# A change to a kernel

A Trainium2 kernel in raw Bass. Each change is traced through the code before it is run; then its result is given, and at the end why.

## The inputs

From the reference program:

~~~python
kernel_name = 'mk_xattn_ffn_d1_seqx_r4_336b1c'
~~~

The reference program's inputs, by name, type and shape:

~~~text
x: float32 [8, 256, 256]
ctx_1024: float32 [8, 256, 256]
L0_xattn_W_q: float32 [256, 256]
L0_xattn_W_k: float32 [256, 256]
L0_xattn_W_v: float32 [256, 256]
L0_xattn_b_v: float32 [256]
L0_xattn_W_o: float32 [256, 256]
L0_xattn_b_o: float32 [256]
L0_ffn_wg: float32 [256, 8]
L0_ffn_w1: float32 [8, 256, 1024]
L0_ffn_b1: float32 [8, 1024]
L0_ffn_w2: float32 [8, 1024, 256]
L0_ffn_b2: float32 [8, 256]
~~~

## The kernel

This version passes the check below. Parts that the changes do not touch are left out, as marked.

~~~python
import struct
from contextlib import ExitStack
import concourse.bass as bass
from concourse import mybir
P = 128
F32 = mybir.dt.float32
F32R = mybir.dt.float32r
BF16 = mybir.dt.bfloat16
I32 = mybir.dt.int32
U32 = mybir.dt.uint32
ALU = mybir.AluOpType
ACT = mybir.ActivationFunctionType
AX_X = mybir.AxisListType.X
HEADS = 16
HD = 16
HPG = 4
GROUPS = HEADS // HPG
VW = 32
PARTS = P // HD
ROWS = P - 2
EPS = 1e-5
MASKED = -1e38
UNITS = 3 * GROUPS
EXPERTS = 8
TOPK = 2
BUFS = 3
Q_PARTS = "hhhmml"
K_PARTS = "hmlhmh"
ONES = struct.unpack("<f", b"\x80\x3f" * 2)[0]
def wait_alone(eng, started, semaphore, value):
    if not isinstance(value, int):
        value = eng.to_reg(value)
    eng.wait_ge(started, 1)
    eng.wait_ge(semaphore, value)
def attention(nc, sem, sb, persist, x, ctx_in, Wq, Wk, Wv, bv, Wo, bo, wg, w1, b1, w2, b2, xn_rows, out):
    B, S, D = x.shape
    x_all, ident, dl_all, expert_all, ps = (persist[k] for k in ("x_all", "ident", "dl_all", "expert_all", "ps"))
    raw1, raw2, b1_sb, b2_bc = (persist[k] for k in ("raw1", "raw2", "b1_sb", "b2_bc"))
    tri, onesb, carry = (persist[k] for k in ("tri", "onesb", "carry"))
    iota_e, iota_s, iota_g, iota_k, iota_p = (persist[k] for k in ("iota_e", "iota_s", "iota_g", "iota_k", "iota_p"))
    started = persist["started"]
    weights_loaded, biases_loaded = persist["weights_loaded"], persist["biases_loaded"]
    max_bank = [ps[:, 0, :], ps[:, 1, :]]
    prob_score = ps[:, 3:6, :].rearrange("p a b -> p (a b)")
    value_bank = ps[:, 7, :]
    bank = [ps[:, 2, :], ps[:, 6, :]]
    w_raw = sb("w_raw", [P, 4, 2, D], F32)
    w_hi = sb("w_hi", [P, 4, 2, D], F32R)
    w_lo = sb("w_lo", [P, 4, 2, D], F32R)
    bv_bc = sb("bv_bc", [P, D], F32)
    bo_bc = sb("bo_bc", [P, D], F32)
    wg_sb = sb("wg_sb", [P, 2, EXPERTS], F32)
    identb = sb("identb", [P, P], BF16)
    mask0 = sb("mask0", [P, HPG, P], BF16)
    mask1 = sb("mask1", [P, 2, P], BF16)
    half = sb("half", [P, 2], F32)
    c_sb = sb("c_sb", [P, 2, S], F32)
    xn = sb("xn", [P, 2, D], F32)
    st1 = sb("st1", [P, 2, 6], F32)
    mv1 = sb("mv1", [P, 2, 2], F32)
    ve1 = sb("ve1", [P, 2, 2], F32)
    rs1 = sb("rs1", [P, 2, 2], F32)
    st2 = sb("st2", [P, 2, 6], F32)
    mv2 = sb("mv2", [P, 2, 2], F32)
    ve2 = sb("ve2", [P, 2, 2], F32)
    rs2 = sb("rs2", [P, 2, 2], F32)
    xT_hi = sb("xT_hi", [P, 2, S], F32R)
    xT_lo = sb("xT_lo", [P, 2, S], F32R)
    cT_hi = sb("cT_hi", [P, 2, S], F32R)
    cT_lo = sb("cT_lo", [P, 2, S], F32R)
    q_part = {c: sb(f"q_{c}", [P, 2, S], BF16) for c in "hml"}
    k_part = {c: sb(f"k_{c}", [P, 2, S], BF16) for c in "hml"}
    q_rest = sb("q_rest", [P, 2, S], F32)
    k_rest = sb("k_rest", [P, 2, S], F32)
    Qs = [sb(f"Qs{b}", [P, HEADS, S], BF16) for b in range(BUFS)]
    Ks = [sb(f"Ks{b}", [P, HEADS, S], BF16) for b in range(BUFS)]
    V = [sb(f"V{q}", [P, 2, HEADS, VW], F32) for q in range(2)]
    nm = sb("nm", [P, 2, HEADS], F32)
    nm_s = sb("nm_s", [P, 2, 2, HEADS], BF16)
    nmT = sb("nmT", [2 * HEADS, S], BF16)
    PT = [sb(f"PT{g}", [P, HPG * (S + P)], F32) for g in range(2)]
    OT = sb("OT", [P, GROUPS, S], F32)
    rec = sb("rec", [P, 2, HEADS], F32)
    attn = sb("attn", [P, 2, HEADS, HD], F32)
    aT_hi = sb("aT_hi", [P, 2, S], F32R)
    aT_lo = sb("aT_lo", [P, 2, S], F32R)
    x2n = sb("x2n", [P, 2, D], F32)
    x2T = sb("x2T", [P, 2, S], F32)
    lg = sb("lg", [P, 2, EXPERTS], F32)
    top8 = sb("top8", [P, 2, 8], F32)
    idx8 = sb("idx8", [P, 2, 8], U32)
    x0_loaded, x_loaded = sem("x0_loaded"), sem("x_loaded")
    ctx_loaded = sem("ctx_loaded")
    wqkvo_loaded = [sem(f"w{n}_loaded") for n in "qkvo"]
    small_loaded = sem("small_loaded")
    const_tmp, const_ready, ones_ready, v_padded = sem("const_tmp"), sem("const_ready"), sem("ones_ready"), sem("v_padded")
    w_hi_ready, w_lo_ready = sem("w_hi_ready"), sem("w_lo_ready")
    ln1_stats, ln1_pow, xn_ready, xbo_ready = sem("ln1_stats"), sem("ln1_pow"), sem("xn_ready"), sem("xbo_ready")
    tx_done = sem("tx_done")
    xT_hi_ready, xT_lo_ready = sem("xT_hi_ready"), sem("xT_lo_ready")
    cT_hi_ready, cT_lo_ready = sem("cT_hi_ready"), sem("cT_lo_ready")
    q_done, k_done, v_done = sem("q_done"), sem("k_done"), sem("v_done")
    q_h_ready, q_rest_ready, q_m_ready, q_l_ready = (sem(f"q_{n}_ready") for n in ("h", "rest", "m", "l"))
    k_h_ready, k_rest_ready, k_m_ready, k_l_ready = (sem(f"k_{n}_ready") for n in ("h", "rest", "m", "l"))
    v_ready = sem("v_ready")
    q_stacked, k_stacked, max_stacked = sem("q_stacked"), sem("k_stacked"), sem("max_stacked")
    q_zeroed = [sem(f"q_zeroed{b}") for b in range(BUFS)]
    k_filled = [sem(f"k_filled{b}") for b in range(BUFS)]
    a_done, max_done, nm_ready, nmT_done, nmT_ready = (sem(n) for n in ("a_done", "max_done", "nm_ready", "nmT_done", "nmT_ready"))
    b_done, exp_done, mask_done, av_done, ot_ready = (sem(n) for n in ("b_done", "exp_done", "mask_done", "av_done", "ot_ready"))
    ott_done, rec_ready, norm_done = sem("ott_done"), sem("rec_ready"), sem("norm_done")
# ... lines 112 to 119 left out
    def steps(step):
        for s in range(-2, B + 1):
            step(s)
    def proj_part(s):
        return s + 2 < B
    def max_part(s):
        return -1 <= s < B - 1
    def score_part(s):
        return 0 <= s < B
    def out_part(s):
        return s >= 1
    def max_unit(u):
        g, part = divmod(u, 3)
        return (1, HPG * g + 2 * part, 2) if part < 2 else (0, HPG * g, HPG)
    def first(s, n):
        return s < n
    def weight(n, which):
        return which[:, n].rearrange("p a b -> p (a b)")
    block = nc.Block()
    with block:
        @block.sync
        def _(sp):
# ... lines 142 to 148 left out
            def stack(dst, parts, which, src, done):
                for part, c in enumerate(parts):
                    if c == which:
                        rows = dst[part::PARTS, :, :]
                        sp.dma_start(rows.rearrange("d (h f) t -> d h (f t)", f=2),
                                     src[:, :, :].rearrange("p f t -> p (f t)")).then_inc(done, 16)
            def step(s):
                to = (s + 2) % BUFS
                if proj_part(s) and s + 3 < B:
                    sp.wait_ge(cT_lo_ready, s + 3)
                    sp.dma_start(c_sb[:, :, :], ctx_tiles[s + 3]).then_inc(ctx_loaded, 16)
                if proj_part(s):
                    if s + 2 < BUFS:
                        sp.wait_ge(q_zeroed[to], 1)
                        sp.wait_ge(k_filled[to], 1)
                    else:
                        sp.wait_ge(b_done, GROUPS * s)
                    sp.wait_ge(q_h_ready, s + 3)
# ... lines 167 to 180 left out
                    sp.dma_start(out_tiles[s - 1], x_all[:, bass.ds(2 * (s - 1), 2), :]).then_inc(x2_stored, 16)
            steps(step)
            sp.wait_ge(x2n_stored, 16 * (B + 1))
            sp.wait_ge(x2_stored, 16 * B)
        @block.gpsimd
        def _(pool):
            pool.dma_start(bv_bc[:, :], bv.rearrange("(a n) -> a n", a=1).broadcast_to([P, D])).then_inc(small_loaded, 16)
            pool.dma_start(bo_bc[:, :], bo.rearrange("(a n) -> a n", a=1).broadcast_to([P, D])).then_inc(small_loaded, 16)
            pool.dma_start(wg_sb[:, :, :], wg.rearrange("(k p) e -> p k e", p=P)).then_inc(small_loaded, 16)
            pool.memset(ident[:, :], 1.0).then_inc(const_tmp, 1)
            pool.wait_ge(const_tmp, 1)
            pool.affine_select(ident[:, :], ident[:, :], [[-1, P]], ALU.is_equal, 0.0, base=0, channel_multiplier=1).then_inc(const_ready, 1)
            def buffer_constants(q):
                pool.memset(V[q][:, :, :, HD:], 0.0).then_inc(v_padded, 1)
                pool.wait_ge(v_padded, q + 1)
                pool.memset(V[q][:, :, :, HD:HD + 1], 1.0).then_inc(ones_ready, 1)
            def fill_keys(b):
                pool.memset(Ks[b][:, :, :].rearrange("p h t -> p (h t)").bitcast(F32), ONES).then_inc(k_filled[b], 1)
            def zero_queries(b):
                pool.memset(Qs[b][:, :, :].rearrange("p h t -> p (h t)").bitcast(F32), 0.0).then_inc(q_zeroed[b], 1)
            def split_rest(rest, part, rest_ready, m_ready, l_ready, stacked, n):
                pool.wait_ge(rest_ready, n + 1)
                if n >= 1:
                    pool.wait_ge(stacked, 96 * n)
                pool.tensor_copy(part["m"][:, :, :].rearrange("p a b -> p (a b)"), rest[:, :, :].rearrange("p a b -> p (a b)")).then_inc(m_ready, 1)
                pool.wait_ge(m_ready, n + 1)
                pool.tensor_tensor(part["l"][:, :, :].rearrange("p a b -> p (a b)"), rest[:, :, :].rearrange("p a b -> p (a b)"),
                                   part["m"][:, :, :].rearrange("p a b -> p (a b)"), ALU.subtract).then_inc(l_ready, 1)
            def mask_constants():
                pool.memset(identb[:, :], 1.0).then_inc(const_tmp, 1)
                pool.memset(mask0[:, :, :], 0.0).then_inc(const_tmp, 1)
                pool.memset(mask1[:, :, :], 0.0).then_inc(const_tmp, 1)
                pool.wait_ge(const_tmp, 4)
                pool.affine_select(identb[:, :], identb[:, :], [[-1, P]], ALU.is_equal, 0.0, base=0, channel_multiplier=1).then_inc(const_ready, 1)
                pool.affine_select(mask1[:, :, :], mask1[:, :, :], [[0, 2], [-1, P]], ALU.is_gt, MASKED, base=0, channel_multiplier=1).then_inc(const_ready, 1)
                pool.affine_select(mask0[:, :, :], mask0[:, :, :], [[0, HPG], [-1, P]], ALU.is_gt, MASKED, base=0, channel_multiplier=1).then_inc(const_tmp, 1)
                pool.wait_ge(const_tmp, 5)
                pool.memset(mask0[0:1, :, 0:1], 0.0).then_inc(const_ready, 1)
            def routing_constants():
                exact = dict(allow_small_or_imprecise_dtypes=True)
                pool.memset(tri[:, :], -1.0).then_inc(const_tmp, 1)
                pool.memset(onesb[:, :], 1.0).then_inc(const_tmp, 1)
                pool.memset(carry[:, :, :], 1.0).then_inc(const_tmp, 1)
                pool.iota(iota_e[:, :], [[1, EXPERTS]], base=0, channel_multiplier=0, **exact).then_inc(const_tmp, 1)
                pool.iota(iota_s[:, :], [[1, P]], base=0, channel_multiplier=0, **exact).then_inc(const_tmp, 1)
                pool.iota(iota_g[:, :], [[1, iota_g.shape[1]]], base=0, channel_multiplier=0, **exact).then_inc(const_tmp, 1)
                pool.iota(iota_k[:, :], [[1, iota_k.shape[1]]], base=1, channel_multiplier=0, **exact).then_inc(const_tmp, 1)
                pool.iota(iota_p[:, :], [[1, 1]], base=0, channel_multiplier=1, **exact).then_inc(const_tmp, 1)
                pool.wait_ge(const_tmp, 8)
                pool.affine_select(tri[:, :], tri[:, :], [[-1, P]], ALU.is_ge, 0.0, base=0, channel_multiplier=1).then_inc(const_tmp, 1)
                pool.memset(carry[:, :, 0:1], 0.0).then_inc(const_tmp, 1)
            def powers(n, stats, mv, ve, rs, done):
                wait_alone(pool, started, stats, 4 * n + 4)
                pool.tensor_scalar(ve[:, 0, :], mv[:, :, 1], EPS, None, ALU.add).then_inc(done, 1)
                pool.tensor_scalar(ve[:, 1, :], mv[:, :, 0], -1.0, None, ALU.mult).then_inc(done, 1)
                wait_alone(pool, started, done, 4 * n + 2)
                pool.tensor_tensor(rs[:, 0, :], ve[:, 0, :], half[:, :], ALU.pow).then_inc(done, 1)
                wait_alone(pool, started, done, 4 * n + 3)
                pool.tensor_tensor(rs[:, 1, :], ve[:, 1, :], rs[:, 0, :], ALU.mult).then_inc(done, 1)
            def norm_powers(n):
                powers(n, ln1_stats, mv1, ve1, rs1, ln1_pow)
            def add_bias(n):
                pool.wait_ge(xn_ready, 2 * (n + 1))
                if first(n, 1):
                    pool.wait_ge(small_loaded, 48)
                xs = x_all[:, bass.ds(2 * n, 2), :]
                pool.tensor_tensor(xs, xs, bo_bc[:, :].unsqueeze(1).broadcast_to([P, 2, D]), ALU.add).then_inc(xbo_ready, 1)
            def mask(s, g):
                wait_alone(pool, started, exp_done, GROUPS * s + g + 1)
                p0 = PT[g % 2][:, 0:HPG * S].rearrange("p (h i) -> p h i", h=HPG)
                p1 = PT[g % 2][:, HPG * S:].rearrange("p (h i) -> p h i", h=HPG)
                pool.affine_select(p0[:, :, 0:1], p0[:, :, 0:1], [[0, HPG], [0, 1]], ALU.is_ge, 0.0, base=0, channel_multiplier=-1)
                pool.affine_select(p0[:, :, 1:P], p0[:, :, 1:P], [[0, HPG], [1, P - 1]], ALU.is_gt, 0.0, base=1, channel_multiplier=-1).then_inc(mask_done, 1)
                pool.affine_select(p1, p1, [[0, HPG], [1, P]], ALU.is_gt, 0.0, base=0, channel_multiplier=-1).then_inc(mask_done, 1)
            def split_context(s):
                pool.wait_ge(cT_hi_ready, s + 3)
                if s > -2:
                    pool.wait_ge(v_done, s + 2)
                pool.tensor_tensor(cT_lo[:, :, :].rearrange("p a b -> p (a b)"), c_sb[:, :, :].rearrange("p a b -> p (a b)"),
                                   cT_hi[:, :, :].rearrange("p a b -> p (a b)").bitcast(F32), ALU.subtract).then_inc(cT_lo_ready, 1)
            def split_queries(s):
                split_rest(q_rest, q_part, q_rest_ready, q_m_ready, q_l_ready, q_stacked, s + 2)
            def split_keys(s):
                split_rest(k_rest, k_part, k_rest_ready, k_m_ready, k_l_ready, k_stacked, s + 2)
            def step(s):
# ... lines 266 to 280 left out
                if out_part(s):
                    powers(s - 1, ln2_stats, mv2, ve2, rs2, ln2_pow)
                if score_part(s) and not B - 3 < s < B:
                    mask(s, 1)
                if s == -1:
                    norm_powers(2)
                if proj_part(s) and s > -2:
                    split_queries(s)
                    split_keys(s)
                if score_part(s):
                    mask(s, 2)
                if proj_part(s) and s != -1 and s + 3 < B:
                    norm_powers(s + 3)
                if s == -2:
# ... lines 295 to 303 left out
            steps(step)
            pool.wait_ge(const_tmp, 15)
        @block.scalar
        def _(act):
            def prefetch(n):
                e = n // 2
                if n % 2 == 0:
                    act.dma_start(raw1[e][:, :, :, :], w1[e].rearrange("(k p) c j -> p k c j", p=P)).then_inc(weights_loaded[e], 16)
                    act.dma_start(b1_sb[e][:, :], b1[e].rearrange("(p c) -> p c", p=P)).then_inc(biases_loaded[e], 16)
                else:
                    act.dma_start(raw2[e][:, :, :], w2[e].rearrange("(p c) m -> p c m", p=P)).then_inc(weights_loaded[e], 16)
                    act.dma_start(b2_bc[e][:, :], b2[e:e + 1, :].broadcast_to([P, D])).then_inc(biases_loaded[e], 16)
            def round_weights(n):
                act.wait_ge(wqkvo_loaded[n], 16)
                act.activation(weight(n, w_hi), weight(n, w_raw), ACT.Copy).then_inc(w_hi_ready, 1)
            def round_bank(dst, src):
                return act.activation(dst[:, :, :].rearrange("p a b -> p (a b)"), src, ACT.Copy)
            def normalise(dst, n, mean_scale, done):
                for t in range(2):
                    x_tile = x_all[:, bass.ds(2 * n + t, 1), :].rearrange("p a m -> p (a m)")
                    act.activation(dst[:, t, :], x_tile, ACT.Identity, bias=mean_scale[:, 1, t:t + 1],
                                   scale=mean_scale[:, 0, t:t + 1]).then_inc(done, 1)
            def norm_x(n):
                wait_alone(act, started, ln1_pow, 4 * (n + 1))
                if not first(n, 1):
                    wait_alone(act, started, tx_done, n)
                normalise(xn, n, rs1, xn_ready)
            def exp(s, g):
                act.wait_ge(b_done, GROUPS * s + g + 1)
                if g >= 2:
                    act.wait_ge(av_done, GROUPS * s + g - 1)
                elif not first(s, 1):
                    act.wait_ge(av_done, GROUPS * (s - 1) + g + 3)
                act.activation(PT[g % 2][:, :], prob_score, ACT.Exp, scale=float(HD) ** -0.5).then_inc(exp_done, 1)
            def values(s, n):
                act.wait_ge(av_done, GROUPS * s + 2 * n + 2)
                if not first(s, 1):
                    act.wait_ge(ott_done, 2 * s)
                act.activation(OT[:, 2 * n:2 * n + 2, :].rearrange("p a b -> p (a b)"), value_bank, ACT.Copy).then_inc(ot_ready, 1)
            def round_attention(s):
                act.wait_ge(at_done, s)
                round_bank(aT_hi, bank[1]).then_inc(aT_hi_ready, 1)
            def round_x(s):
                act.wait_ge(tx_done, s + 3)
                if not first(s, -1):
                    act.wait_ge(q_done, s + 2)
                round_bank(xT_hi, bank[0]).then_inc(xT_hi_ready, 1)
            def round_context(s):
                act.wait_ge(ctx_loaded, 16 * (s + 3))
                if not first(s, -1):
                    act.wait_ge(v_done, s + 2)
                round_bank(cT_hi, c_sb[:, :, :].rearrange("p a b -> p (a b)")).then_inc(cT_hi_ready, 1)
            def round_queries(s):
                act.wait_ge(q_done, s + 3)
                if not first(s, -1):
                    act.wait_ge(q_stacked, 96 * (s + 2))
                round_bank(q_part["h"], bank[1]).then_inc(q_h_ready, 1)
            def round_keys(s):
                act.wait_ge(k_done, s + 3)
                if not first(s, -1):
                    act.wait_ge(k_stacked, 96 * (s + 2))
                round_bank(k_part["h"], bank[0]).then_inc(k_h_ready, 1)
            def normalise_x2(s):
                act.wait_ge(ln2_pow, 4 * s)
                act.wait_ge(x2n_stored, 16 * s)
                normalise(x2n, s - 1, rs2, x2n_ready)
            def copy_x2(s):
                act.wait_ge(x2t_done, s)
                round_bank(x2T, bank[1]).then_inc(x2T_ready, 1)
            def copy_maxima(s):
                act.wait_ge(nmT_done, s + 2)
                if not first(s, 0):
                    act.wait_ge(max_stacked, 16 * (s + 1))
                act.activation(nmT[:, :], bank[1][0:2 * HEADS, 0:S], ACT.Copy).then_inc(nmT_ready, 1)
                wait_alone(act, started, nmT_ready, s + 2)
                act.dma_start(Qs[(s + 1) % BUFS][ROWS:ROWS + 2, :, :], nmT[:, :]).then_inc(max_stacked, 16)
            def step(s):
                if s == -1:
# ... lines 382 to 387 left out
                elif B - 3 < s < B:
# ... lines 389 to 406 left out
                    prefetch(s - (B - 2) + 2)
                else:
                    if proj_part(s):
                        round_context(s)
# ... lines 411 to 414 left out
                    if score_part(s):
                        exp(s, 0)
                        exp(s, 1)
                    if first(s, -1):
                        round_weights(2)
                    if proj_part(s):
# ... lines 421 to 423 left out
                    if proj_part(s):
                        round_keys(s)
                    if first(s, -1):
                        round_weights(3)
                    if out_part(s):
# ... lines 429 to 447 left out
        def _(dve):
            dve.memset(half[:, :], -0.5).then_inc(started, 1)
            dve.memset(x2n[:, :, :], 0.0).then_inc(x2n_stored, 16)
            def norm_stats(tiles, st, mv, stats, n):
                for t in range(2):
                    dve.bn_stats(st[:, t, :], tiles[:, t, :]).then_inc(stats, 1)
                wait_alone(dve, started, stats, 4 * n + 2)
                for t in range(2):
                    dve.bn_aggr(mv[:, t, :], st[:, t, :]).then_inc(stats, 1)
            def split_weights(n):
                dve.wait_ge(w_hi_ready, n + 1)
                dve.tensor_tensor(weight(n, w_lo), weight(n, w_raw), weight(n, w_hi).bitcast(F32), ALU.subtract).then_inc(w_lo_ready, 1)
            def split_lo(lo, hi, src, hi_ready, n, done):
                dve.wait_ge(hi_ready, n)
                dve.tensor_tensor(lo[:, :, :].rearrange("p a b -> p (a b)"), src,
                                  hi[:, :, :].rearrange("p a b -> p (a b)").bitcast(F32), ALU.subtract).then_inc(done, 1)
            def rest(dst, src, h, h_ready, l_ready, n, done):
                dve.wait_ge(h_ready, n + 1)
                if n >= 1:
                    dve.wait_ge(l_ready, n)
                dve.tensor_tensor(dst[:, :, :].rearrange("p a b -> p (a b)"), src,
                                  h[:, :, :].rearrange("p a b -> p (a b)"), ALU.subtract).then_inc(done, 1)
            def top_two(n):
                wait_alone(dve, started, lg_ready, n + 1)
                for t in range(2):
                    dve.max(top8[:, t, :], lg[:, t, :]).then_inc(top_ready, 1)
                wait_alone(dve, started, top_ready, 4 * n + 2)
                for t in range(2):
                    dve.max_index(idx8[:, t, :], top8[:, t, :], lg[:, t, :]).then_inc(top_ready, 1)
                dve.tensor_tensor(dl_all[:, bass.ds(2 * n, 2)], top8[:, :, 1], top8[:, :, 0], ALU.subtract).then_inc(top_used, 1)
                dve.wait_ge(top_ready, 4 * n + 4)
                for k in range(TOPK):
                    dve.tensor_copy(expert_all[:, k, bass.ds(2 * n, 2)], idx8[:, :, k]).then_inc(top_used, 1)
            def maxima(s, pair):
                for u in (2 * pair, 2 * pair + 1):
                    dve.wait_ge(a_done, UNITS * (s + 1) + u + 1)
                    if u == 0 and not first(s, 0):
                        dve.wait_ge(nm_ready, 2 * (s + 1))
                    tile, h, count = max_unit(u)
                    dve.tensor_reduce(nm[:, tile, h:h + count], max_bank[u % 2].rearrange("p (h j) -> p h j", h=count),
                                      AX_X, ALU.max, negate=True).then_inc(max_done, 1)
            def normalise(s, t):
                dve.wait_ge(ott_done, 2 * (s - 1) + t + 1)
                heads = bank[1 - t].rearrange("p (h c) -> p h c", c=VW)
                dve.reciprocal(rec[:, t, :], heads[:, :, HD]).then_inc(rec_ready, 1)
                dve.wait_ge(rec_ready, 2 * (s - 1) + t + 1)
                dve.tensor_tensor(attn[:, t], heads[:, :, 0:HD], rec[:, t, :].unsqueeze(2).broadcast_to([P, HEADS, HD]),
                                  ALU.mult).then_inc(norm_done, 1)
            def add_value_bias(s):
                dve.wait_ge(v_done, s + 2)
                if first(s, 1):
                    dve.wait_ge(ones_ready, s + 2)
                    dve.wait_ge(small_loaded, 48)
                dve.tensor_tensor(V[(s + 1) % 2][:, :, :, 0:HD],
                                  bank[0].rearrange("p (t h d) -> p t h d", t=2, h=HEADS),
                                  bv_bc[:, :].rearrange("p (h d) -> p h d", h=HEADS).unsqueeze(1).broadcast_to([P, 2, HEADS, HD]),
                                  ALU.add).then_inc(v_ready, 1)
            def add_output(s):
                x2 = x_all[:, bass.ds(2 * (s - 1), 2), :]
                dve.wait_ge(op_done, s)
                dve.wait_ge(xbo_ready, s)
                dve.tensor_tensor(x2, bank[1].rearrange("p (t m) -> p t m", t=2), x2, ALU.add).then_inc(x2_ready, 1)
                wait_alone(dve, started, x2_ready, s)
                norm_stats(x2, st2, mv2, ln2_stats, s - 1)
            def next_stats(s):
                if first(s, -1):
                    dve.wait_ge(x_loaded, 16)
                dve.wait_ge(xn_ready, 2 * (s + 3))
                norm_stats(x_all[:, bass.ds(2 * (s + 3), 2), :], st1, mv1, ln1_stats, s + 3)
            def logits(s):
                dve.wait_ge(rt_done, s)
                dve.tensor_copy(lg[:, :, :], bank[0][:, 0:2 * EXPERTS].rearrange("p (t e) -> p t e", t=2)).then_inc(lg_ready, 1)
                top_two(s - 1)
            def split_maxima(s):
                dve.wait_ge(max_done, UNITS * (s + 2))
                if not first(s, 0):
                    dve.wait_ge(nmT_done, s + 1)
                dve.tensor_copy(nm_s[:, :, 0, :], nm[:, :, :]).then_inc(nm_ready, 1)
                dve.wait_ge(nm_ready, 2 * (s + 1) + 1)
                dve.tensor_tensor(nm_s[:, :, 1, :], nm[:, :, :], nm_s[:, :, 0, :], ALU.subtract).then_inc(nm_ready, 1)
            def split_x(s):
                split_lo(xT_lo, xT_hi, bank[0], xT_hi_ready, s + 3, xT_lo_ready)
            def split_queries(s):
                rest(q_rest, bank[1], q_part["h"], q_h_ready, q_l_ready, s + 2, q_rest_ready)
            def split_keys(s):
                rest(k_rest, bank[0], k_part["h"], k_h_ready, k_l_ready, s + 2, k_rest_ready)
            def split_attention(s):
                split_lo(aT_lo, aT_hi, bank[1], aT_hi_ready, s, aT_lo_ready)
            def step(s):
                if first(s, -1):
                    dve.wait_ge(x0_loaded, 16)
                    norm_stats(x_all[:, 0:2, :], st1, mv1, ln1_stats, 0)
# ... lines 540 to 552 left out
                elif B - 3 < s < B:
# ... lines 554 to 572 left out
                    if out_part(s):
                        logits(s)
                else:
                    if max_part(s):
                        add_value_bias(s)
# ... lines 578 to 587 left out
                    if max_part(s):
                        maxima(s, 1)
                    if first(s, -1):
                        split_weights(2)
                    if proj_part(s):
                        split_queries(s)
                    if proj_part(s) and not first(s, -1) and not (s + 3 >= B):
                        next_stats(s)
                    if proj_part(s):
                        split_keys(s)
                    if first(s, -1):
                        next_stats(s)
                        split_weights(3)
                    if max_part(s):
                        maxima(s, 2)
                        maxima(s, 3)
                    if out_part(s):
                        logits(s)
                    if max_part(s):
                        maxima(s, 4)
                        maxima(s, 5)
                        split_maxima(s)
            steps(step)
            dve.wait_ge(top_used, 3 * B)
        @block.tensor
        def _(pe):
            def a_scores(s, pair):
                Q, K = Qs[(s + 1) % BUFS], Ks[(s + 1) % BUFS]
                for u in (2 * pair, 2 * pair + 1):
                    if u == 0:
                        pe.wait_ge(q_stacked, 96 * (s + 2))
                        pe.wait_ge(k_stacked, 96 * (s + 2))
                        if first(s, 0):
                            pe.wait_ge(const_ready, 4)
                    if not (first(s, 0) and u < 2):
                        pe.wait_ge(max_done, UNITS * (s + 1) + u - 1)
                    tile, h0, count = max_unit(u)
                    width = (tile + 1) * P
                    for h in range(count):
                        pe.matmul(max_bank[u % 2][:, h * width:(h + 1) * width], Q[0:ROWS, h0 + h, tile * P:(tile + 1) * P],
                                  K[0:ROWS, h0 + h, 0:width], start=(h == 0), stop=False, skip_group_check=True)
                    diag = max_bank[u % 2].rearrange("p (h j) -> p h j", h=count)[:, :, tile * P:]
                    pe.matmul(diag, identb[:, :], mask1[:, :, :] if tile else mask0[:, :, :],
                              start=False, stop=True, skip_group_check=True).then_inc(a_done, 1)
            def b_scores(s, g):
                if g == 0:
                    pe.wait_ge(max_stacked, 16 * (s + 1))
                if not (first(s, 1) and g == 0):
                    pe.wait_ge(exp_done, GROUPS * s + g)
                for hh in range(HPG):
                    h = HPG * g + hh
                    pe.matmul(prob_score[:, hh * S:(hh + 1) * S], Ks[s % BUFS][:, h, 0:P], Qs[s % BUFS][:, h, :], start=True, stop=True)
                for hh in range(HPG):
                    h = HPG * g + hh
                    last = pe.matmul(prob_score[:, HPG * S + hh * P:HPG * S + (hh + 1) * P], Ks[s % BUFS][:, h, P:S], Qs[s % BUFS][:, h, P:S],
                                     start=True, stop=True)
                last.then_inc(b_done, 1)
            def values(s, g):
                pe.wait_ge(mask_done, 2 * (GROUPS * s + g + 1))
                if g == 0:
                    pe.wait_ge(v_ready, s + 1)
                    if not first(s, 1):
                        pe.wait_ge(ot_ready, 2 * s)
                if g == 2:
                    pe.wait_ge(ot_ready, 2 * s + 1)
                for hh in range(HPG):
                    h = HPG * g + hh
                    out = value_bank[VW * hh:VW * hh + VW, (g % 2) * S:(g % 2) * S + S]
                    pe.matmul(out, V[s % 2][:, 0, h, :], PT[g % 2][:, hh * S:(hh + 1) * S], start=True, stop=False)
                    last = pe.matmul(out[:, P:S], V[s % 2][:, 1, h, :], PT[g % 2][:, HPG * S + hh * P:HPG * S + (hh + 1) * P],
                                     start=False, stop=True)
                last.then_inc(av_done, 1)
            def turn_values(s, t):
                if t == 0:
                    pe.wait_ge(ot_ready, 2 * s)
                    if not (s > B - 1):
                        pe.wait_ge(nmT_ready, s + 1)
                elif max_part(s):
                    pe.wait_ge(v_ready, s + 2)
                elif not score_part(s):
                    pe.wait_ge(lg_ready, s - 1)
                for g in range(GROUPS):
                    last = pe.transpose(bank[1 - t][:, g * P:(g + 1) * P], OT[:, g, t * P:(t + 1) * P], ident[:, :])
                last.then_inc(ott_done, 1)
            def turn(to, tile, done):
                for k in range(2):
                    for t in range(2):
                        last = pe.transpose(to[:, k * S + t * P:k * S + (t + 1) * P], tile(t)[:, k * P:(k + 1) * P], ident[:, :])
                last.then_inc(done, 1)
            def turn_x(s):
                pe.wait_ge(xn_ready, 2 * (s + 3))
                if out_part(s):
                    pe.wait_ge(norm_done, 2 * s)
                elif max_part(s):
                    pe.wait_ge(v_ready, s + 2)
                else:
                    pe.wait_ge(const_ready, 1)
                turn(bank[0], lambda t: xn[:, t, :], tx_done)
            def turn_attention(s):
                pe.wait_ge(norm_done, 2 * s)
                turn(bank[1], lambda t: attn[:, t].rearrange("p h d -> p (h d)"), at_done)
            def turn_x2(s):
                pe.wait_ge(x2n_ready, 2 * s)
                if proj_part(s):
                    pe.wait_ge(q_rest_ready, s + 3)
                turn(bank[1], lambda t: x2n[:, t, :], x2t_done)
            def turn_maxima(s):
                pe.wait_ge(nm_ready, 2 * (s + 2))
                if out_part(s):
                    pe.wait_ge(lg_ready, s)
                elif score_part(s):
                    pe.wait_ge(k_rest_ready, s + 3)
                else:
                    pe.wait_ge(k_rest_ready, s + 2)
                for t in range(2):
                    last = pe.matmul(bank[1][0:2 * HEADS, t * P:(t + 1) * P], nm_s[:, t].rearrange("p a h -> p (a h)"), identb[:, :],
                                     start=True, stop=True)
                last.then_inc(nmT_done, 1)
            def project_turned(to, n, hi, lo, done):
                for f in range(2):
                    m = 0
                    for k in range(2):
                        for w, a in ((w_hi, hi), (w_lo, hi), (w_hi, lo)):
                            m += 1
                            last = pe.matmul(to[:, f * S:(f + 1) * S], w[:, n, k, f * P:(f + 1) * P], a[:, k, :],
                                             start=(m == 1), stop=(m == 6))
                last.then_inc(done, 1)
            def project(to, n, hi, lo, done):
                for t in range(2):
                    m = 0
                    for k in range(2):
                        for a, w in ((hi, w_hi), (lo, w_hi), (hi, w_lo)):
                            m += 1
                            last = pe.matmul(to[:, t * D:(t + 1) * D], a[:, k, t * P:(t + 1) * P], w[:, n, k, :],
                                             start=(m == 1), stop=(m == 6))
                last.then_inc(done, 1)
            def queries(s):
                pe.wait_ge(xT_lo_ready, s + 3)
                if first(s, -1):
                    pe.wait_ge(w_lo_ready, 1)
                elif out_part(s):
                    pe.wait_ge(x2_ready, s)
                elif first(s, 0):
                    pe.wait_ge(nmT_ready, s + 2)
                else:
                    pe.wait_ge(q_rest_ready, s + 2)
                project_turned(bank[1], 0, xT_hi, xT_lo, q_done)
            def keys(s):
                pe.wait_ge(cT_lo_ready, s + 3)
                if first(s, -1):
                    pe.wait_ge(w_lo_ready, 2)
                project_turned(bank[0], 1, cT_hi, cT_lo, k_done)
            def project_values(s):
                if first(s, 1):
                    pe.wait_ge(k_rest_ready, s + 2)
                    pe.wait_ge(w_lo_ready, 4)
                project(bank[0], 2, cT_hi, cT_lo, v_done)
            def outputs(s):
                pe.wait_ge(aT_lo_ready, s)
                project(bank[1], 3, aT_hi, aT_lo, op_done)
            def router(s):
                pe.wait_ge(x2T_ready, s)
                if first(s, 2):
                    pe.wait_ge(small_loaded, 48)
                if proj_part(s):
# ... lines 753 to 755 left out
                for t in range(2):
                    for k in range(2):
                        last = pe.matmul(bank[0][:, t * EXPERTS:(t + 1) * EXPERTS], x2T[:, k, t * P:(t + 1) * P],
                                         wg_sb[:, k, :], start=(k == 0), stop=(k == 1))
                last.then_inc(rt_done, 1)
            def step(s):
                if s == -1:
# ... lines 763 to 863 left out
def experts(nc, sem, sb, persist, out, w1, b1, w2, b2, xn_rows):
    E, D, C, _ = w1.shape
    T = xn_rows.shape[0]
    TILES = T // P
    KT = TOPK * TILES
    CAP = TOPK * T // E
    ST = CAP // P
    SLOTS = E * ST
# ... lines 872 to 877 left out
    base = sb("base", [P, E, KT], F32)
# ... lines 879 to 909 left out
    Y = [sb(f"Y{q}", [P, ST, D], F32) for q in range(2)]
# ... lines 911 to 925 left out
    def half_of(small, spare, e, c):
        if e < E - 1 or c < 4:
            return small[c % 4][:, :]
        return spare[:, (c - 4) // 2, 4 * (c % 2):4 * (c % 2) + 4, :].rearrange("p c j -> p (c j)")
    def h_hi_of(e, c):
        return half_of(h_hi, w1_hi[0], e, c)
    def h_lo_of(e, c):
        return half_of(h_lo, w1_lo[0], e, c)
    out_rows = out.rearrange("b s m -> (b s) m")
    def steps(step):
        def run(eng):
            step(0, 0, 0)
            step(1, 1, 0)
            for e in range(2, E - 2):
                step(e, e % 2, e // 2)
            step(E - 2, 0, E // 2 - 1)
            step(E - 1, 1, E // 2 - 1)
        return run
    def static(e, n):
        return isinstance(e, int) and e >= n
    block = nc.Block()
    with block:
        @block.sync
        def _(sp):
            def step(e, q, it):
                if static(e, E - 2):
                    return
                sp.wait_ge(wh_ready, 4 * (e + 1))
                wait_alone(sp, started, wl_ready, 4 * (e + 1))
                wait_alone(sp, started, xt_done, e + 1)
                sp.dma_start(raw1[q][:, :, :, :], w1[e + 2].rearrange("(k p) c j -> p k c j", p=P)).then_inc(weights_loaded[q], 16)
                sp.dma_start(raw2[q][:, :, :], w2[e + 2].rearrange("(p c) m -> p c m", p=P)).then_inc(weights_loaded[q], 16)
                wait_alone(sp, started, hr_ready, C * (e + 1))
                sp.dma_start(b1_sb[q][:, :], b1[e + 2].rearrange("(p c) -> p c", p=P)).then_inc(biases_loaded[q], 16)
                wait_alone(sp, started, biased, 2 * (e + 1))
                sp.dma_start(b2_bc[q][:, :], b2[bass.ds(e + 2, 1), :].broadcast_to([P, D])).then_inc(biases_loaded[q], 16)
# ... lines 962 to 965 left out
        def _(pool):
            def gather(e, q):
                wait_alone(pool, started, gidx_ready, e + 1)
                if not (isinstance(e, int) and e < 2):
                    wait_alone(pool, started, xt_done, e - 1)
                for j in range(ST):
                    pool.indirect_dma_start(Xg[q][:, j, :], None, xn_rows[:, :],
                                            bass.IndirectOffsetOnAxis(ap=gather_idx[q][:, j:j + 1], axis=0)).then_inc(gathered[q][j], 16)
            def step(e, q, it):
                if not static(e, E - 2):
                    gather(e + 2, q)
                pool.wait_ge(sidx_ready, e + 1)
                if not (isinstance(e, int) and e < 1):
                    wait_alone(pool, started, scattered[1 - q], 16 * ST * (it + q))
                for j in range(ST):
                    wait_alone(pool, started, y_ready, ST * e + j + 1)
                    pool.indirect_dma_start(out_rows[:, :], bass.IndirectOffsetOnAxis(ap=scatter_idx[q][:, j:j + 1], axis=0),
                                            Y[q][:, j, :], None, bounds_check=T - 1, oob_is_err=False, compute_op=ALU.add).then_inc(scattered[q], 16)
            pool.wait_ge(placed_b, 1)
            pool.tensor_tensor(in_tile[:, :, 1, :], eq[:, :, :], iota_k[:, :].unsqueeze(2).broadcast_to([P, KT, SLOTS]), ALU.mult).then_inc(placed_k, 1)
# ... lines 986 to 994 left out
            def split_weights(e, q, it):
                act.wait_ge(weights_loaded[q], 32 * (it + 1))
                if not (isinstance(e, int) and e < 2):
                    act.wait_ge(f2_part, C * (e - 1))
                for k in range(2):
                    act.activation(w1_hi[q][:, k], raw1[q][:, k], ACT.Copy).then_inc(wh_ready, 1)
                for k in range(2):
                    act.activation(w2_hi[q][:, 4 * k:4 * k + 4], raw2[q][:, 4 * k:4 * k + 4], ACT.Copy).then_inc(wh_ready, 1)
            def turn_rows(e, q):
                act.wait_ge(xt_done, e + 1)
                if not (isinstance(e, int) and e < 2):
                    act.wait_ge(h_done, C * (e - 1))
                for k in range(2):
                    act.activation(XT_hi[q][:, k, :], xt_bank[:, k, :], ACT.Copy).then_inc(xt_hi_ready, 1)
# ... lines 1009 to 1027 left out
        def _(dve):
            chain = [0]
            def then(ins):
                chain[0] += 1
                ins.then_inc(placed_a, 1)
                dve.wait_ge(placed_a, chain[0])
# ... lines 1034 to 1064 left out
            def scatter_rows(e, q, it):
                if not (isinstance(e, int) and e < 2):
                    dve.wait_ge(scattered[q], 16 * ST * it)
                dve.tensor_copy(scatter_idx[q][:, :], to_row[:, bass.ds(ST * e, ST)]).then_inc(sidx_ready, 1)
            def weights_part(e, q, n):
                dve.wait_ge(wh_ready, 4 * e + n + 1)
                if n < 2:
                    dve.tensor_tensor(w1_lo[q][:, n], raw1[q][:, n], w1_hi[q][:, n].bitcast(F32), ALU.subtract).then_inc(wl_ready, 1)
                else:
                    k = n - 2
                    dve.tensor_tensor(w2_lo[q][:, 4 * k:4 * k + 4], raw2[q][:, 4 * k:4 * k + 4],
                                      w2_hi[q][:, 4 * k:4 * k + 4].bitcast(F32), ALU.subtract).then_inc(wl_ready, 1)
            def turn_rows(e, q):
                for k in range(2):
                    dve.wait_ge(xt_hi_ready, 2 * e + k + 1)
                    dve.tensor_tensor(XT_lo[q][:, k, :], xt_bank[:, k, :], XT_hi[q][:, k, :].bitcast(F32), ALU.subtract).then_inc(xt_lo_ready, 1)
            def step(e, q, it):
# ... lines 1082 to 1084 left out
                for c in range(C):
# ... lines 1086 to 1093 left out
                    if isinstance(e, int) and e < 1 and c == C - 1:
                        dve.wait_ge(gate_table_done, 1)
                        dve.tensor_reduce(slot_gate[:, :], h_bank[0][:, 0:3 * SLOTS].rearrange("p (a g) -> p g a", a=3), AX_X, ALU.add).then_inc(slot_gate_ready, 1)
                        dve.wait_ge(slot_gate_ready, 1)
                if not static(e, E - 1):
                    turn_rows(e + 1, 1 - q)
                scatter_rows(e, q, it)
                if e == E - 1:
                    for j in range(ST):
                        dve.wait_ge(last_y_done, j + 1)
                        dve.tensor_tensor(Yb[:, j, :], last_bank[j], b2_bc[q][:, :], ALU.add).then_inc(biased, 1)
                        wait_alone(dve, started, biased, 2 * e + j + 1)
                        dve.tensor_scalar(Y[q][:, j, :], Yb[:, j, :], slot_gate[:, ST * e + j:ST * e + j + 1], None, ALU.mult).then_inc(y_ready, 1)
                    return
                dve.wait_ge(f2_part, C * (e + 1))
                for n in range(2):
                    dve.tensor_tensor(Yb[:, 2 * n:2 * n + 2, :], y_bank[n].rearrange("p (j m) -> p j m", j=2),
                                      b2_bc[q][:, :].unsqueeze(1).broadcast_to([P, 2, D]), ALU.add).then_inc(biased, 1)
                for j in range(ST):
                    if j % 2 == 0:
# ... lines 1114 to 1132 left out
        def _(pe):
            pe.wait_ge(placed_a, 1)
            oh = onehot[:, :, :].rearrange("p e n -> p (e n)")
            pe.matmul(ps[:, 0, 0:E * KT], tri[:, :], oh, start=True, stop=True)
            pe.matmul(ps[:, 0, E * KT:2 * E * KT], onesb[:, :], oh, start=True, stop=True).then_inc(counted, 1)
            pe.wait_ge(placed_k, 2)
            for n in range(KT):
                if n % 8 == 0:
                    pe.wait_ge(placed_b, n // 8 + 2)
                last = pe.matmul(ps[:, 1, 0:2 * SLOTS], in_slot[:, n, :], in_tile[:, n].rearrange("p a g -> p (a g)"),
                                 start=(n == 0), stop=(n == KT - 1))
            last.then_inc(table_done, 1)
            def turn_rows(e, q, it):
                if isinstance(e, int) and e < 1:
                    pe.wait_ge(gidx_ready, 2)
                else:
                    pe.wait_ge(xt_lo_ready, 2 * e)
                for j in range(ST):
                    pe.wait_ge(gathered[q][j], 16 * (it + 1))
                    for k in range(2):
                        last = pe.transpose(xt_bank[:, k, j * P:(j + 1) * P], Xg[q][:, j, k * P:(k + 1) * P], ident[:, :])
                last.then_inc(xt_done, 1)
            def step(e, q, it):
                def layer1(c):
# ... lines 1157 to 1163 left out
                    for k in range(2):
                        if c == 0:
                            pe.wait_ge(xt_lo_ready, 2 * e + k + 1)
                        for w, a in ((w1_hi, XT_hi), (w1_lo, XT_hi), (w1_hi, XT_lo)):
                            n += 1
                            last = pe.matmul(h_bank[c % 4], w[q][:, k, c, :], a[q][:, k, :], start=(n == 1), stop=(n == 6))
                    last.then_inc(h_done, 1)
                def layer2(c):
                    pe.wait_ge(hl_ready, C * e + c + 1)
                    if c == 0 and not (isinstance(e, int) and e < 1):
                        pe.wait_ge(biased, 2 * e)
                    for j in range(ST):
                        for n, (a, w) in enumerate(((h_hi, w2_hi), (h_lo, w2_hi), (h_hi, w2_lo))):
                            last = pe.matmul(y_bank[j // 2][:, (j % 2) * D:(j % 2 + 1) * D], a[c % 4][:, j * P:(j + 1) * P], w[q][:, c, :],
                                             start=(c == 0 and n == 0 and j % 2 == 0), stop=(c == C - 1 and n == 2), skip_group_check=True)
                    last.then_inc(f2_part, 1)
                def last_layer2(j):
                    for c in range(C):
                        if j == 0:
                            pe.wait_ge(hl_ready, C * e + c + 1)
                        if j == 0 and c == 0:
                            pe.wait_ge(biased, 2 * e)
                        for n, (a, w) in enumerate(((h_hi_of, w2_hi), (h_lo_of, w2_hi), (h_hi_of, w2_lo))):
                            last = pe.matmul(last_bank[j], a(e, c)[:, j * P:(j + 1) * P], w[q][:, c, :],
                                             start=(c == 0 and n == 0), stop=(c == C - 1 and n == 2))
                    last.then_inc(last_y_done, 1)
                if e == E - 1:
                    for c in range(C):
# ... lines 1192 to 1198 left out
                for c in range(C):
# ... lines 1200 to 1202 left out
                    if c == C - 4 and isinstance(e, int) and e < 1:
                        pe.wait_ge(in_gate_ready, 3)
                        pe.wait_ge(hr_ready, 5)
                        for n in range(KT):
                            last = pe.matmul(h_bank[0][:, 0:3 * SLOTS], in_slot[:, n, :], in_gate[:, n].rearrange("p a g -> p (a g)"),
                                             start=(n == 0), stop=(n == KT - 1))
                        last.then_inc(gate_table_done, 1)
                    if c == C - 4 and not static(e, E - 1):
                        turn_rows(e + 1, 1 - q, it + q)
            turn_rows(0, 0, 0)
            steps(step)(pe)
def program(nc, x, ctx_1024, Wq, Wk, Wv, bv, Wo, bo, wg, w1, b1, w2, b2, out):
    B, S, D = x.shape
    T = B * S
    C = w1.shape[2]
    KT = TOPK * T // P
    with ExitStack() as ctx:
        def sem(name):
            return ctx.enter_context(nc.semaphore(name))
        def sb(name, shape, dt):
            return ctx.enter_context(nc.sbuf_tensor(name, shape, dt))
        xn_rows = nc.dram_tensor("xn_rows", [T, D], F32, kind="Internal").ap()
        persist = {
# ... lines 1226 to 1241 left out
            "ps": ctx.enter_context(nc.psum_tensor("ps", [P, 8, 512], F32)),
# ... lines 1243 to 1246 left out
        for part, args in ((attention, (x, ctx_1024, Wq, Wk, Wv, bv, Wo, bo, wg, w1, b1, w2, b2, xn_rows, out)),
                           (experts, (out, w1, b1, w2, b2, xn_rows))):
            with ExitStack() as own:
                part(nc, sem, lambda n, s, d: own.enter_context(nc.sbuf_tensor(n, s, d)), persist, *args)
_INS = ['x', 'ctx_1024', 'L0_xattn_W_q', 'L0_xattn_W_k', 'L0_xattn_W_v', 'L0_xattn_b_v', 'L0_xattn_W_o', 'L0_xattn_b_o',
        'L0_ffn_wg', 'L0_ffn_w1', 'L0_ffn_b1', 'L0_ffn_w2', 'L0_ffn_b2']
def lay_out(name, a):
    if name == "ctx_1024":
        return a.transpose(0, 2, 1)
    if name in ("L0_xattn_W_q", "L0_xattn_W_k"):
        d = a.shape[0]
        return a.reshape(d, HEADS // 2, 2, HD).transpose(0, 2, 3, 1).reshape(d, d)
    if name == "L0_ffn_w1":
        e, d, h = a.shape
        return a.reshape(e, d, P, h // P).transpose(0, 1, 3, 2)
    return a
def kernel(**inputs):
# ... lines 1264 to 1269 left out
    for name in _INS:
        a = _np.ascontiguousarray(lay_out(name, _np.asarray(inputs[name])))
        arrays[f"in_{name}_dram"] = a
        args.append(nc.dram_tensor(f"in_{name}_dram", a.shape, _mybir.dt.from_np(a.dtype), kind="ExternalInput").ap())
    out = nc.dram_tensor("out_0_dram", inputs["x"].shape, F32, kind="ExternalOutput").ap()
# ... lines 1275 to 1278 left out
~~~

## The check

Each version is built for the chip and then run in the instruction-level simulator with its race detector on. The run must end, and the outputs must be finite and agree with the reference within bounds. A version can fail by a data race, a semaphore race, a deadlock, NaN or inf, wrong values, a read of memory that it has not written, or a refusal by the build. The simulator fills memory that was never written with NaN and refuses most reads of bytes that still belong to an earlier tile. The race detector takes semaphore waits and drains, with what follows from them, as order. Queue order serves between TensorE's matmuls and transposes, except in the row-tile case below; on another engine it does not order a compute instruction's write after an earlier compute instruction's read, whatever the distance. It also counts as data races, when nothing orders them, two engines on one PSUM bank and 32-partition quadrant, reads included; two matmuls from different row tiles of one tiling mode into one bank and quadrant; and two Pool instructions in which different Q7 cores both read or both write the same 16 partitions, the cores being counted from each operand's start partition. A wait on an engine's compute instruction covers its earlier compute instructions. Most reads of SBUF or PSUM bytes last written under another tensor's name are refused, padding included.

## Change 1, to the kernel above

~~~diff
--- before.py
+++ after.py
@@ -51,8 +51,9 @@
     bo_bc = sb("bo_bc", [P, D], F32)
     wg_sb = sb("wg_sb", [P, 2, EXPERTS], F32)
     identb = sb("identb", [P, P], BF16)
-    mask0 = sb("mask0", [P, HPG, P], BF16)
-    mask1 = sb("mask1", [P, 2, P], BF16)
+    mask0 = sb("mask0", [P, P], F32)
+    mask1 = sb("mask1", [P, S], F32)
+    unread = sb("unread", [P, 2, 2 * S], F32)
     half = sb("half", [P, 2], F32)
     c_sb = sb("c_sb", [P, 2, S], F32)
     xn = sb("xn", [P, 2, D], F32)
@@ -208,14 +209,14 @@
                                    part["m"][:, :, :].rearrange("p a b -> p (a b)"), ALU.subtract).then_inc(l_ready, 1)
             def mask_constants():
                 pool.memset(identb[:, :], 1.0).then_inc(const_tmp, 1)
-                pool.memset(mask0[:, :, :], 0.0).then_inc(const_tmp, 1)
-                pool.memset(mask1[:, :, :], 0.0).then_inc(const_tmp, 1)
+                pool.memset(mask0[:, :], 0.0).then_inc(const_tmp, 1)
+                pool.memset(mask1[:, :], 0.0).then_inc(const_tmp, 1)
                 pool.wait_ge(const_tmp, 4)
                 pool.affine_select(identb[:, :], identb[:, :], [[-1, P]], ALU.is_equal, 0.0, base=0, channel_multiplier=1).then_inc(const_ready, 1)
-                pool.affine_select(mask1[:, :, :], mask1[:, :, :], [[0, 2], [-1, P]], ALU.is_gt, MASKED, base=0, channel_multiplier=1).then_inc(const_ready, 1)
-                pool.affine_select(mask0[:, :, :], mask0[:, :, :], [[0, HPG], [-1, P]], ALU.is_gt, MASKED, base=0, channel_multiplier=1).then_inc(const_tmp, 1)
+                pool.affine_select(mask1[:, P:], mask1[:, P:], [[-1, P]], ALU.is_gt, MASKED, base=0, channel_multiplier=1).then_inc(const_ready, 1)
+                pool.affine_select(mask0[:, :], mask0[:, :], [[-1, P]], ALU.is_gt, MASKED, base=0, channel_multiplier=1).then_inc(const_tmp, 1)
                 pool.wait_ge(const_tmp, 5)
-                pool.memset(mask0[0:1, :, 0:1], 0.0).then_inc(const_ready, 1)
+                pool.memset(mask0[0:1, 0:1], 0.0).then_inc(const_ready, 1)
             def routing_constants():
                 exact = dict(allow_small_or_imprecise_dtypes=True)
                 pool.memset(tri[:, :], -1.0).then_inc(const_tmp, 1)
@@ -484,8 +485,14 @@
                     if u == 0 and not first(s, 0):
                         dve.wait_ge(nm_ready, 2 * (s + 1))
                     tile, h, count = max_unit(u)
-                    dve.tensor_reduce(nm[:, tile, h:h + count], max_bank[u % 2].rearrange("p (h j) -> p h j", h=count),
-                                      AX_X, ALU.max, negate=True).then_inc(max_done, 1)
+                    if u == 0 and first(s, 0):
+                        dve.wait_ge(const_ready, 4)
+                    width = (tile + 1) * P
+                    for i in range(count):
+                        cols = slice(i * width, (i + 1) * width)
+                        last = dve.tensor_tensor_reduce(unread[:, u % 2, cols], max_bank[u % 2][:, cols], (mask1 if tile else mask0)[:, :], -1.0, -MASKED,
+                                                        ALU.add, ALU.min, nm[:, tile, h + i:h + i + 1])
+                    last.then_inc(max_done, 1)
             def normalise(s, t):
                 dve.wait_ge(ott_done, 2 * (s - 1) + t + 1)
                 heads = bank[1 - t].rearrange("p (h c) -> p h c", c=VW)
@@ -617,18 +624,14 @@
                     if u == 0:
                         pe.wait_ge(q_stacked, 96 * (s + 2))
                         pe.wait_ge(k_stacked, 96 * (s + 2))
-                        if first(s, 0):
-                            pe.wait_ge(const_ready, 4)
                     if not (first(s, 0) and u < 2):
                         pe.wait_ge(max_done, UNITS * (s + 1) + u - 1)
                     tile, h0, count = max_unit(u)
                     width = (tile + 1) * P
                     for h in range(count):
-                        pe.matmul(max_bank[u % 2][:, h * width:(h + 1) * width], Q[0:ROWS, h0 + h, tile * P:(tile + 1) * P],
-                                  K[0:ROWS, h0 + h, 0:width], start=(h == 0), stop=False, skip_group_check=True)
-                    diag = max_bank[u % 2].rearrange("p (h j) -> p h j", h=count)[:, :, tile * P:]
-                    pe.matmul(diag, identb[:, :], mask1[:, :, :] if tile else mask0[:, :, :],
-                              start=False, stop=True, skip_group_check=True).then_inc(a_done, 1)
+                        last = pe.matmul(max_bank[u % 2][:, h * width:(h + 1) * width], Q[0:ROWS, h0 + h, tile * P:(tile + 1) * P],
+                                         K[0:ROWS, h0 + h, 0:width], start=True, stop=True)
+                    last.then_inc(a_done, 1)
             def b_scores(s, g):
                 if g == 0:
                     pe.wait_ge(max_stacked, 16 * (s + 1))
~~~

### Trace

1. Hunks in order.
 - Allocations: `mask0` goes from [P,4,128] BF16 to [P,128] F32, `mask1` from [P,2,128] BF16 to [P,256] F32, and `unread` [P,2,512] F32 is new.
 - `mask_constants`: the same memsets and selects, with the select on `mask1` now limited to columns `P:`.
 - `maxima`: one `tensor_reduce` per unit becomes 2 or 4 `tensor_tensor_reduce` calls that read PSUM bank 0 or 1 and a mask, and write `unread` and a column of `nm`. A wait on `const_ready` is added.
 - `a_scores`: the mask matmul and PE's wait `const_ready >= 4` go away, each score matmul is its own group, and `a_done` rides on the last.

2. Space. Growth is `unread` 2*512*4 = 4096 bytes, `mask0` -512 and `mask1` +512, so 4096 net. With S = D = 256, the printed attention buffers come to about 136 KB before the change; Qs and Ks are 49152 of that, the weights 24576 and PT 12288. The y-bank and C-slice shapes suggest B = 8 and C = 8, which puts the persistent tensors near 55 KB. The total is near 195 KB against about 213 KB usable. Part of the allocation of `program` is left out, but the margin is well over the growth.

3. Mask contents. The `const_tmp` counts are ident 1, then identb, mask0 and mask1, reaching 4. `pool.wait_ge(const_tmp, 4)` orders the memsets before the selects. The select keeps 0 where p - i > 0, and writes -1e38 elsewhere. For `mask1`, columns 0..127 stay 0 and column 128+i is open for i < p. For `mask0`, column i is open for i < p; row 0 would be fully masked, but after `const_tmp` 5 the memset of `mask0[0:1, 0:1]` opens its column 0. This is the old pattern without the repeated head axis. Every byte of both masks is written under its own name.

4. Shapes per unit. Unit 0 is (1, 0, 2): width 256, slices 0:256 and 256:512, mask `mask1` [P,256], outputs `nm[:,1,0:1]` and `nm[:,1,1:2]`. Unit 2 is (0, 0, 4): width 128, four slices up to 512, mask `mask0` [P,128], outputs `nm[:,0,0..3]`. Unit 11 is (0, 12, 4), outputs `nm[:,0,12..15]`. Tile 1 gets heads 0..15 over eight units of 2, and tile 0 gets 16 over four units of 4. All 32 columns of `nm` are written each step.

5. Does the arithmetic still give minus the maximum? With factor -1.0, `ALU.add`, then `ALU.min` from the start value `-MASKED` = 1e38, each element is -(score + mask), and the result is the minimum of these and 1e38. Open entries give -score and masked ones about 1e38, so the minimum is -max over open columns. Every row has an open column. This equals the old `negate=True` max. The reading of the two constants as factor and start value follows their argument order; the Trainium skill does not say how this instruction takes them. The values chosen fit exactly that reading. All numbers stay finite below 3.4e38.

6. Operand legality. Only one tensor input is in PSUM, the other in SBUF, which satisfies the Trainium skill's PSUM page rule of at most one PSUM tensor input per VectorE instruction. Outputs are fp32 in SBUF. All start at partition 0, so no instruction has two SBUF inputs in different quadrants.

7. The removed PE wait. Its uses were the reads of identb and the masks. Who orders identb before `turn_maxima` now? DVE at s = -1, u = 0 runs `dve.wait_ge(const_ready, 4)`; later `split_maxima(-1)` raises `nm_ready` to 2; `turn_maxima` begins with `pe.wait_ge(nm_ready, 2 * (s + 2))`, which is 2 at s = -1. The chain Pool, DVE, PE covers identb. Reads of ident start with `turn_x` at s = -2 behind `const_ready >= 1`, whose increment is ident's. The Q and K fills are covered by SP's waits on `q_zeroed` and `k_filled` before the stacking DMAs that PE waits for.

8. Could the moved wait deadlock? Formerly PE needed `const_ready` 4 before its first `a_done`, and DVE stood at `a_done >= 1` for that. DVE now stands at `a_done`, then `const_ready`, at the same point of its stream. Pool therefore has no new dependence on DVE progress, even with part of `step` unseen. The increments are 1 (ident), then identb, mask1 and mask0's memset, all from Pool, so value 4 is met by exactly one set.

9. PSUM banks 0 and 1. PE for unit u waits for `max_done >= 12*(s+1) + u - 1`. At s = -1, units 0 and 1 have no wait and no earlier reader in the loop; unit 2 waits for 1, meaning unit 0 reduced. At s = 0, unit 0 waits for 11, covering unit 10, the last user of bank 0. `max_done` rises once per unit, on the last reduction, and a wait on it covers the earlier reductions of that unit. DVE reads only after `a_done`, on the last score matmul; TensorE matmuls complete in program order by the Trainium skill's TensorE page. No collision appears.

10. Does `start=True` per head damage a neighbour? The Trainium skill's PSUM page says `first_mm` clears bits and not data. Each head is one complete matmul, and no later score matmul accumulates into the bank, so cleared bits cost nothing. Each group also closes with `stop=True` before the next opens, so dropping `skip_group_check` leaves no open group.

11. `unread` and `nm`. `unread` is never read; half u%2 is rewritten by unit u+2. That unit waits for its `a_done`, whose PE matmuls waited for unit u's `max_done`, so even write after write is ordered by semaphores. Within a unit, the slices are disjoint. `nm` is read in `split_maxima` after `max_done >= 12*(s+2)`; for s = -1 that is 12, all units. Its rewrite at s >= 0 sits behind `nm_ready >= 2*(s+1)`, after both readers. The masks are never rewritten.

12. Weighing. No fault was found in order, count, shape, contents or space. The riskiest new access is DVE's read of `mask1` and `mask0`, closed by `dve.wait_ge(const_ready, 4)`, with PE's identb read closed by `nm_ready`. What remains is whether the builder and simulator take the reduction's constants as step 5 reads them. The forecast is a pass.

Verdict before the run: it passes the check (chance of passing: 87 in 100).

### Result

The version passed the check. It also gave the right result on a Trainium2 chip.

## Why change 1 passed

A near version read memory that it had not written, or went out of bounds:

~~~text
RuntimeError: Attempt to read data for sbuf tensor xT_scr (id: 66) accessed memory that's uninitialized
~~~

From that version to this one (the hunks that bear on the fault; one other is left out):

~~~diff
--- before.py
+++ after.py
@@ -52,6 +52,7 @@
     wg_sb = sb("wg_sb", [P, 2, EXPERTS], F32)
     identb = sb("identb", [P, P], BF16)
-    mask0 = sb("mask0", [P, HPG, P], BF16)
-    mask1 = sb("mask1", [P, 2, P], BF16)
+    mask0 = sb("mask0", [P, P], F32)
+    mask1 = sb("mask1", [P, S], F32)
+    unread = sb("unread", [P, 2, 2 * S], F32)
     half = sb("half", [P, 2], F32)
     c_sb = sb("c_sb", [P, 2, S], F32)
@@ -76,5 +77,4 @@
     Ks = [sb(f"Ks{b}", [P, HEADS, S], BF16) for b in range(BUFS)]
     V = [sb(f"V{q}", [P, 2, HEADS, VW], F32) for q in range(2)]
-    xT_scr = sb("xT_scr", [P, 128], F32)
     nm = sb("nm", [P, 2, HEADS], F32)
     nm_s = sb("nm_s", [P, 2, 2, HEADS], BF16)
@@ -210,12 +210,12 @@
             def mask_constants():
                 pool.memset(identb[:, :], 1.0).then_inc(const_tmp, 1)
-                pool.memset(mask0[:, :, :], 0.0).then_inc(const_tmp, 1)
-                pool.memset(mask1[:, :, :], 0.0).then_inc(const_tmp, 1)
+                pool.memset(mask0[:, :], 0.0).then_inc(const_tmp, 1)
+                pool.memset(mask1[:, :], 0.0).then_inc(const_tmp, 1)
                 pool.wait_ge(const_tmp, 4)
                 pool.affine_select(identb[:, :], identb[:, :], [[-1, P]], ALU.is_equal, 0.0, base=0, channel_multiplier=1).then_inc(const_ready, 1)
-                pool.affine_select(mask1[:, :, :], mask1[:, :, :], [[0, 2], [-1, P]], ALU.is_gt, MASKED, base=0, channel_multiplier=1).then_inc(const_ready, 1)
-                pool.affine_select(mask0[:, :, :], mask0[:, :, :], [[0, HPG], [-1, P]], ALU.is_gt, MASKED, base=0, channel_multiplier=1).then_inc(const_tmp, 1)
+                pool.affine_select(mask1[:, P:], mask1[:, P:], [[-1, P]], ALU.is_gt, MASKED, base=0, channel_multiplier=1).then_inc(const_ready, 1)
+                pool.affine_select(mask0[:, :], mask0[:, :], [[-1, P]], ALU.is_gt, MASKED, base=0, channel_multiplier=1).then_inc(const_tmp, 1)
                 pool.wait_ge(const_tmp, 5)
-                pool.memset(mask0[0:1, :, 0:1], 0.0).then_inc(const_ready, 1)
+                pool.memset(mask0[0:1, 0:1], 0.0).then_inc(const_ready, 1)
             def routing_constants():
                 exact = dict(allow_small_or_imprecise_dtypes=True)
@@ -486,11 +486,12 @@
                         dve.wait_ge(nm_ready, 2 * (s + 1))
                     tile, h, count = max_unit(u)
-                    if tile == 0:
-                        for i in range(4):
-                            r = dve.tensor_tensor_reduce(xT_scr[:, :], max_bank[u % 2][:, i*128:(i+1)*128], xT_scr[:, :], 1.0, -1e30, ALU.add, ALU.max, nm[:, tile, h + i:h + i + 1])
-                        r.then_inc(max_done, 1)
-                    else:
-                        dve.tensor_reduce(nm[:, tile, h:h + count], max_bank[u % 2].rearrange("p (h j) -> p h j", h=count),
-                                      AX_X, ALU.max, negate=True).then_inc(max_done, 1)
+                    if u == 0 and first(s, 0):
+                        dve.wait_ge(const_ready, 4)
+                    width = (tile + 1) * P
+                    for i in range(count):
+                        cols = slice(i * width, (i + 1) * width)
+                        last = dve.tensor_tensor_reduce(unread[:, u % 2, cols], max_bank[u % 2][:, cols], (mask1 if tile else mask0)[:, :], -1.0, -MASKED,
+                                                        ALU.add, ALU.min, nm[:, tile, h + i:h + i + 1])
+                    last.then_inc(max_done, 1)
             def normalise(s, t):
                 dve.wait_ge(ott_done, 2 * (s - 1) + t + 1)
@@ -624,6 +625,4 @@
                         pe.wait_ge(q_stacked, 96 * (s + 2))
                         pe.wait_ge(k_stacked, 96 * (s + 2))
-                        if first(s, 0):
-                            pe.wait_ge(const_ready, 4)
                     if not (first(s, 0) and u < 2):
                         pe.wait_ge(max_done, UNITS * (s + 1) + u - 1)
~~~

The most exposed place is the second tensor operand that `tensor_tensor_reduce` needs and `tensor_reduce` did not. Here it is `(mask1 if tile else mask0)[:, :]`. Pool writes every column of both masks with `pool.memset(mask0[:, :], 0.0)` and `pool.memset(mask1[:, :], 0.0)`, then the selects and the small memset. DVE reads them only after `dve.wait_ge(const_ready, 4)`, whose four increments are ident's, identb's, mask1's and mask0's last write.

The near version passed `xT_scr[:, :]` both as output and as second input, and no printed line of it writes `xT_scr` before the first call. Its message names exactly that tensor as uninitialized. The passing version splits the roles: `unread` is only written, the masks are only read.

The values hold too. With -1.0, `-MASKED`, `ALU.add` and `ALU.min`, open columns give -score and masked ones about 1e38, so the minimum is the negated maximum. PE's dropped wait is replaced for identb through DVE's wait and `nm_ready`. The rule that memory must be written before it is read comes from the check's text and the message. The near version's other differences, such as 1.0 with `ALU.max`, are not run past this stop.

The trace in hindsight. The forecast was right. Step 3 with step 8 decided it: the masks are fully written and the wait for 4 covers all four increments; step 7 closed the identb read that lost its wait. Recounted: growth 4096 bytes, unit 2 at s = -1 waits for `max_done` 1, unit 0 at s = 0 waits for 11, `split_maxima` waits for 12. Step 2 rested on a guess for the persistent tensors, since those lines are left out; the build's acceptance settles the space. Step 5 inferred the roles of -1.0 and `-MASKED` from argument order; the right result in the simulator and on the chip settles that reading for this call.

To carry over. When a one-input reduction becomes a two-input one, check who writes the second operand in full before its first read and which wait orders it; when a mask moves from one engine to another, also check what now orders any constant that the old wait covered besides the mask.
